# A change to a kernel

A Trainium2 kernel in raw Bass. Each change is traced through the code before it is run; then its result is given, and at the end why.

## The inputs

From the reference program:

~~~python
kernel_name = 'mk_adaln_ffn_d1_seqx_r8_1d7a0b'
~~~

The reference program's inputs, by name, type and shape:

~~~text
x: float32 [8, 128, 256]
cond_2048: float32 [8, 256]
L0_cond_Wq: float32 [128, 128]
L0_cond_Wo: float32 [128, 128]
L0_ffn_gate_w: float32 [32, 256]
L0_ffn_w1: float32 [32, 256, 176]
L0_ffn_w2: float32 [32, 176, 256]
L0_ffn_w3: float32 [32, 256, 176]
L0_ffn_sw1: float32 [256, 352]
L0_ffn_sw2: float32 [352, 256]
L0_ffn_sw3: float32 [256, 352]
~~~

## The kernel

This version passes the check below. Parts that the changes do not touch are left out, as marked.

~~~python
from contextlib import ExitStack
import concourse.bass as bass
from concourse import mybir
F32 = mybir.dt.float32
F32R = mybir.dt.float32r
I32 = mybir.dt.int32
U32 = mybir.dt.uint32
ALU = mybir.AluOpType
ACT = mybir.ActivationFunctionType
AX = mybir.AxisListType
P = 128
NB, D, T = 8, 128, 256
NH, DK = 8, 16
E, TOPK, CAP = 32, 6, 256
INTER, SI = 176, 352
TOK = NB * D
STEPS = NB * NH // 2
ROW = T + E + 1
TRASH = E * CAP
YROWS = TOK + CAP
DV = DK + 1
HL = 32 + NB
HEADW = 112
C_ID, C_UP = 0, 128
C_SEL = 256
C_IOTA = C_SEL + 4 * P
C_SPLIT = C_IOTA + E
C_TRASH = C_SPLIT + 2
C_DIAG = C_TRASH + 1
NCONST = C_DIAG + NB
def wait_apart(engine, signal, value, met, met_value):
    if not isinstance(value, int):
        register = engine.alloc_register()
        engine.reg_add(register, value, 0)
        value = register
    engine.wait_ge(met, met_value)
    engine.wait_ge(signal, value)
def build(nc, x, cond, wq, wo, gate_w, w1, w2, w3, sw1, sw2, sw3, cst, csti, out):
    ctx = ExitStack()
    with ctx:
        def sb(name, shape, dt=F32):
            return ctx.enter_context(nc.sbuf_tensor(name, shape, dt))
        def sem(name):
            return ctx.enter_context(nc.semaphore(name))
        rows_dram = nc.dram_tensor("expert_rows", [TRASH + P, ROW], F32).ap()
        y_dram = [nc.dram_tensor(f"y{i}", [YROWS, T], F32).ap() for i in range(2)]
        ps = ctx.enter_context(nc.psum_tensor("ps", [P, 8, 512], F32))
        X = sb("X", [P, NB, T])
        XFT = sb("XFT", [P, 2, TOK])
        SW13 = sb("SW13", [P, 2, 2, SI])
        SW2 = sb("SW2", [P, 3, T])
        RING = 4
        TAIL = INTER - HEADW
# ... lines 54 to 57 left out
        C = sb("C", [P, NCONST])
        CI = sb("CI", [P, NB + 2], I32)
        IDENT = C[:, C_ID:C_ID + P]
        ZERO = sb("ZERO", [P, T])
        FILL = sb("FILL", [P, 2, ROW])
# ... lines 63 to 76 left out
def attention(nc, sb, sem, ps, x, cond, wq, wo, gate_w, sw1, sw2, sw3, cst, csti,
              rows_dram, y_dram, X, XFT, SW13, SW2, C, CI, IDENT, ZERO, FILL, s_w, s_yzero, load_expert):
    with ExitStack() as ctx:
        def sb(name, shape, dt=F32):
            return ctx.enter_context(nc.sbuf_tensor(name, shape, dt))
        MASKB = sb("MASKB", [P, NB, T])
        XM = sb("XM", [P, NB, T])
        XI = sb("XI", [P, NB, T])
        INVC = sb("INVC", [HL, T])
        INVD = sb("INVD", [HL, NB, T], F32R)
        XV = sb("XV", [P, T])
        COND = sb("COND", [HL, T])
        WQ = sb("WQ", [P, D])
        WO = sb("WO", [P, D])
        WOT = sb("WOT", [P, P])
        GW = sb("GW", [E, T])
        GWT = sb("GWT", [P, 2, E])
        MASKT = sb("MASKT", [P, 2, NB])
        WQT = sb("WQT", [P, D])
        WQR = sb("WQR", [P, 4, 2, 4, DK])
        SEL = sb("SEL", [8, 2, 2, P], F32R)
        UP = sb("UP", [P, P], F32R)
        MASKED = sb("MASKED", [NB, 1])
        XS = sb("XS", [P, HL])
        SV = sb("SV", [HL, 2, 4, 32], F32R)
        HI = sb("HI", [P, 2, T], F32R)
        QA = sb("QA", [P, 4, T], F32R)
        QB = sb("QB", [P, 4, T], F32R)
        VS = sb("VS", [P, 2, NH, DV])
        VP = sb("VP", [P, 2, NH, DV])
        EX = sb("EX", [P, 4, 2, 2, T])
        NEGMAX = sb("NEGMAX", [P, 2, 2])
        NM2 = sb("NM2", [P, 2, 2, 2])
        NMT = sb("NMT", [8, P], F32R)
        U = sb("U", [P, 2, T])
        RDEN = sb("RDEN", [P, 2 * NH, 1])
        CTX = sb("CTX", [P, 2, P])
        CTT = sb("CTT", [P, T])
        PAY = sb("PAY", [P, ROW])
        YT = sb("YT", [P, 2, P])
        LG = sb("LG", [P, E])
        TOP = sb("TOP", [P, 8])
        TOPI = sb("TOPI", [P, 8], U32)
        TOPF = sb("TOPF", [P, 8])
        NTOP = sb("NTOP", [P, 1])
        ESUM = sb("ESUM", [P, 1])
        RSUM = sb("RSUM", [P, 1])
        ES = sb("ES", [P, E])
        ONEH = sb("ONEH", [P, TOPK, E])
        PICK = sb("PICK", [P, TOPK, E])
        CHOSEN = sb("CHOSEN", [P, E], F32R)
        BEFORE = sb("BEFORE", [P, E], F32R)
        ONES = sb("ONES", [P, P], F32R)
        PLACE = sb("PLACE", [P, TOPK])
        FITS = sb("FITS", [P, TOPK])
        SLOTF = sb("SLOTF", [P, TOPK])
        SLOT = sb("SLOT", [P, TOPK], I32)
        s_wload = sem("wq_wo_gate_consts_loaded")
        s_x0 = sem("x_loaded")
        s_mask = sem("mask_loaded")
        s_rowfill = sem("rows_filled")
        s_pre = sem("pool_prepared")
        s_tset = sem("setup_transposed")
        s_eset = sem("setup_copied")
        s_wqr = sem("wq_spread")
        s_xm = sem("x_masked")
        s_xs = sem("x_summed")
        s_svp = sem("masked_v_summed")
        s_sv = sem("masked_v_copied")
        s_invd = sem("mask_inverted")
        s_svl = sem("masked_v_split")
        s_cond = sem("condition_loaded")
# ... lines 149 to 153 left out
        s_vp = sem("v_projected")
        s_hi = sem("high_part_ready")
        s_ab = sem("q_operands_ready")
        s_xv = sem("xv_ready")
# ... lines 158 to 168 left out
        s_wo = sem("out_projected")
        s_y = sem("y_copied")
        s_ytc = sem("yt_copied")
        s_xft = sem("xft_stored")
        s_lg = sem("logits_ready")
        s_top = sem("top_found")
        s_es = sem("router_exp_ready")
# ... lines 176 to 184 left out
        B_PO, B_PJ, B_NM, B_FIN = 4, 5, 6, 7
        def scores(t2):
            return ps[:, 2 * t2:2 * t2 + 2, :]
        block = ctx.enter_context(nc.Block())
        @block.sync
        def _(sp):
            sp.dma_start(WQ[:], wq).then_inc(s_wload, 16)
            sp.dma_start(C[:], cst).then_inc(s_wload, 16)
            sp.dma_start(WO[:], wo).then_inc(s_wload, 16)
            sp.dma_start(GW[:], gate_w).then_inc(s_wload, 16)
            sp.wait_ge(s_zero, 1)
            for n in range(2):
                sp.dma_start(COND[32 * n:32 * n + NB, :], cond).then_inc(s_cond, 16)
            sp.dma_start(CI[:], csti).then_inc(s_wload, 16)
            sp.dma_start(X[:], x.rearrange("b p t -> p b t")).then_inc(s_x0, 16)
            sp.dma_start(MASKB[:].rearrange("p b t -> p (b t)"),
                         cond.rearrange("(a b) t -> a (b t)", a=1).broadcast_to([P, NB * T])).then_inc(s_mask, 16)
            sp.wait_ge(s_pre, 1)
            for k in range(2):
                sp.dma_start(rows_dram[0:TRASH].rearrange("(e k p) c -> k p e c", k=2, p=P)[k],
                             FILL[:, k:k + 1, :].broadcast_to([P, E, ROW])).then_inc(s_rowfill, 16)
            for y in y_dram:
                sp.dma_start(y.rearrange("(n p) t -> p n t", p=P),
                             ZERO[:].unsqueeze(1).broadcast_to([P, YROWS // P, T])).then_inc(s_yzero, 16)
            for i, w in enumerate((sw1, sw3)):
                sp.dma_start(SW13[:, :, i, :], w.rearrange("(k p) n -> p k n", p=P)).then_inc(s_w, 16)
            for i in range(3):
                k = min(P, SI - i * P)
                sp.dma_start(SW2[0:k, i, :], sw2[i * P:i * P + k, :]).then_inc(s_w, 16)
            for e in range(3):
                load_expert(sp, e, e)
        @block.gpsimd
        def _(po):
            nc.gpsimd.memset(COND[:], 0.0).then_inc(s_zero, 1)
            order = [0]
            def link(ins):
                order[0] += 1
                ins.then_inc(s_pool, 1)
                po.wait_ge(s_pool, order[0])
            link(nc.gpsimd.memset(ZERO[:], 0.0))
            link(nc.gpsimd.memset(FILL[:], 0.0))
            po.wait_ge(s_wload, 80)
            nc.gpsimd.tensor_copy(FILL[:, :, ROW - 1], CI[:, NB:NB + 2].bitcast(F32)).then_inc(s_pre, 1)
            po.wait_ge(s_x0, 16)
            po.wait_ge(s_mask, 16)
            nc.gpsimd.tensor_tensor(XM[:, 0:1, :], X[:, 0:1, :], MASKB[:, 0:1, :], ALU.mult).then_inc(s_xm, 1)
            po.wait_ge(s_xm, 1)
            nc.gpsimd.tensor_copy(XV[:], XM[:, 0, :]).then_inc(s_xv, 1)
            nc.gpsimd.memset(ONES[:].bitcast(F32), 1.0)
            nc.gpsimd.memset(BEFORE[:].bitcast(F32), 0.0)
            nc.gpsimd.tensor_tensor(XM[:, 1:NB, :], X[:, 1:NB, :], MASKB[:, 1:NB, :], ALU.mult).then_inc(s_xm, 1)
            po.wait_ge(s_xm, 2)
            po.wait_ge(s_eset, 1)
            def values(b, used):
                po.wait_ge(s_vs, b + 1)
                if used:
                    po.wait_ge(s_pv, 2 * b)
                nc.gpsimd.tensor_copy(VP[:, :, :, DK], MASKT[:, :, bass.ds(b, 1)].broadcast_to([P, 2, NH]))
                nc.gpsimd.tensor_copy(VP[:, :, :, 0:DK].rearrange("p k h d -> p (k h) d"),
                                      VS[:, :, :, 0:DK].rearrange("p k h d -> p (k h) d")).then_inc(s_ve, 1)
            values(0, False)
            po.wait_ge(s_rowfill, 32)
            def batch(b):
                po.wait_ge(s_vp, b)
                nc.gpsimd.tensor_copy(XV[:], XM[:, bass.ds(b, 1), :].rearrange("p a t -> p (a t)")).then_inc(s_xv, 1)
            def keep_features(b):
                po.wait_ge(s_ytc, b + 1)
                nc.gpsimd.tensor_copy(XFT[:, :, bass.ds(b * P, P)], YT[:]).then_inc(s_xft, 1)
            def scatter(b, used):
                if used:
                    po.wait_ge(s_scat, 16 * TOPK * b)
                nc.gpsimd.tensor_copy(PAY[:, ROW - 1:ROW], CI[:, bass.ds(b, 1)].bitcast(F32)).then_inc(s_slot, 1)
                wait_apart(po, s_place, b + 1, s_rowfill, 32)
                nc.gpsimd.tensor_scalar(FITS[:], PLACE[:], float(CAP), None, ALU.is_lt).then_inc(s_slot, 1)
                nc.gpsimd.tensor_scalar(SLOTF[:], TOPF[:, 0:TOPK], float(CAP), C[:, C_TRASH:C_TRASH + 1],
                                        ALU.mult, ALU.subtract).then_inc(s_slot, 1)
                wait_apart(po, s_slot, 7 * b + 3, s_rowfill, 32)
                nc.gpsimd.tensor_tensor(SLOTF[:], SLOTF[:], PLACE[:], ALU.add).then_inc(s_slot, 1)
                wait_apart(po, s_slot, 7 * b + 4, s_rowfill, 32)
                nc.gpsimd.tensor_tensor(SLOTF[:], SLOTF[:], FITS[:], ALU.mult).then_inc(s_slot, 1)
                wait_apart(po, s_slot, 7 * b + 5, s_rowfill, 32)
                nc.gpsimd.tensor_scalar(SLOT[:], SLOTF[:], C[:, C_TRASH:C_TRASH + 1], None, ALU.add).then_inc(s_slot, 1)
                wait_apart(po, s_rs, b + 1, s_rowfill, 32)
                nc.gpsimd.tensor_scalar(PAY[:, T:T + E], ES[:], RSUM[:, 0:1], None, ALU.mult).then_inc(s_slot, 1)
                wait_apart(po, s_slot, 7 * b + 7, s_rowfill, 32)
                for k in range(TOPK):
                    po.indirect_dma_start(out=rows_dram, out_offset=bass.IndirectOffsetOnAxis(ap=SLOT[:, k:k + 1], axis=0),
                                          in_=PAY[:], in_offset=None).then_inc(s_scat, 16)
            batch(1)
            batch(2)
            values(1, True)
            keep_features(0)
            batch(3)
            values(2, True)
            scatter(0, False)
            keep_features(1)
            with po.Fori(3, NB - 1) as b:
                batch(b + 1)
                values(b, True)
                scatter(b - 2, True)
                keep_features(b - 1)
            values(NB - 1, True)
            scatter(NB - 3, True)
            keep_features(NB - 2)
            scatter(NB - 2, True)
            keep_features(NB - 1)
            scatter(NB - 1, True)
            po.wait_ge(s_scat, 16 * TOPK * NB)
        @block.tensor
        def _(pe):
            pe.wait_ge(s_wload, 80)
            pe.wait_ge(s_cond, 32)
            nc.tensor.transpose(ps[:, B_PJ, 0:P], WQ[:], IDENT)
            for k in range(2):
                nc.tensor.transpose(ps[:, B_PJ, P + k * E:P + (k + 1) * E], GW[:, k * P:(k + 1) * P], C[0:E, C_ID:C_ID + E])
            for k in range(2):
                nc.tensor.transpose(ps[:, B_PJ, 192 + k * NB:192 + (k + 1) * NB], COND[0:NB, k * P:(k + 1) * P],
                                    C[0:NB, C_ID:C_ID + NB])
            nc.tensor.transpose(ps[:, B_PJ, 256:256 + P], WO[:], IDENT).then_inc(s_tset, 1)
            def project(b, half):
                for i in range(2):
                    ins = nc.tensor.matmul(ps[:, B_PJ, i * T:(i + 1) * T],
                                           WQR[:, 2 * half + i].rearrange("p h r d -> p (h r d)"),
                                           XM[:, bass.ds(b, 1), :].rearrange("p a t -> p (a t)"), start=True, stop=True)
                ins.then_inc(s_pj, 1)
            def project_v(b):
                pe.wait_ge(s_xv, b + 1)
                for k in range(2):
                    ins = nc.tensor.matmul(ps[:, B_PJ, k * P:(k + 1) * P], XV[:, k * P:(k + 1) * P], WQT[:],
                                           start=True, stop=True)
                ins.then_inc(s_vp, 1)
            def score(b, j, free):
                if free:
                    pe.wait_ge(s_ex, 4 * b + j - 1)
                if j in (0, 2):
                    pe.wait_ge(s_ab, 2 * b + 1 + j // 2)
                for hh in range(2):
                    for k in range(2):
                        ins = nc.tensor.matmul(scores(j % 2)[:, hh, k * T:(k + 1) * T],
                                               QA[64 * hh:64 * hh + 64, j, k * P:(k + 1) * P],
                                               QB[64 * hh:64 * hh + 64, j, :], start=(k == 0), stop=False,
                                               skip_group_check=True)
                ins.then_inc(s_sc, 1)
# ... lines 328 to 335 left out
            def weigh(b, g, po_used):
                pe.wait_ge(s_ex, 4 * b + 2 * g + 2)
                if g == 0:
                    pe.wait_ge(s_ve, b + 1)
                    if po_used:
                        pe.wait_ge(s_u, b)
                    for n in range(2):
                        nc.tensor.matmul(ps[:, B_PO, n * T:(n + 1) * T], SV[:, n].rearrange("p i d -> p (i d)"),
                                         INVD[:, bass.ds(b, 1), :].rearrange("p a n -> p (a n)"),
                                         start=(n == 0), stop=False, skip_group_check=True)
                for k in range(2):
                    for i in range(4):
                        h = 4 * g + i
                        ins = nc.tensor.matmul(ps[32 * i:32 * i + DV, B_PO, g * T:(g + 1) * T], VP[:, k, h, :],
                                               EX[:, h // 2, h % 2, k, :], start=False, stop=(k == 1),
                                               skip_group_check=True)
                ins.then_inc(s_pv, 1)
            def turn_max(b, j):
                pe.wait_ge(s_nm, 4 * b + j + 1)
                nc.tensor.transpose(ps[0:8, B_NM, 0:P], NM2[:].rearrange("p k r h -> p (k r h)"), IDENT).then_inc(s_nt, 1)
            def turn_sums(b, used):
                if used:
# ... lines 358 to 363 left out
            def turn_context(b):
                pe.wait_ge(s_ct, b + 1)
                for q in range(2):
                    ins = nc.tensor.transpose(ps[:, B_FIN, q * P:(q + 1) * P], CTX[:, q, :], IDENT)
                ins.then_inc(s_ctt, 1)
# ... lines 369 to 372 left out
                                           start=True, stop=True)
                ins.then_inc(s_wo, 1)
            def logits(b):
                pe.wait_ge(s_ytc, b + 1)
                for k in range(2):
                    ins = nc.tensor.transpose(ps[:, B_FIN, E + k * P:E + (k + 1) * P], YT[:, k, :], IDENT)
                for k in range(2):
                    ins = nc.tensor.matmul(ps[:, B_FIN, 0:E], YT[:, k, :], GWT[:, k, :], start=(k == 0), stop=(k == 1))
                ins.then_inc(s_lg, 1)
            def count(b):
                pe.wait_ge(s_ch, b + 1)
                pe.wait_ge(s_y, b + 1)
                nc.tensor.matmul(ps[:, B_FIN, 0:E], UP[:], CHOSEN[:], start=True, stop=False)
                nc.tensor.matmul(ps[:, B_FIN, 0:E], ONES[:], BEFORE[:], start=False, stop=True).then_inc(s_ct2, 1)
            def step(b, j, has_prev, has_prev2, has_next, first=False):
                if j < 3:
                    score(b, j + 1, has_prev or j > 0)
                elif has_next:
                    score(b + 1, 0, True)
                shift(b, j)
                if j == 0 and has_prev2:
                    logits(b - 2)
                if j == 3 and has_prev:
                    turn_context(b - 1)
                if j == 2:
                    weigh(b, 0, has_prev)
                if j == 0 and has_prev:
                    weigh(b - 1, 1, True)
                if j == 0 and has_next:
                    pe.wait_ge(s_ab, 2 * b + 2)
                    project_v(b + 1)
                if j == 1:
                    if has_prev2:
                        count(b - 2)
                    if has_next:
                        pe.wait_ge(s_vs, b + 2)
                        project(b + 1, 0)
                if j == 2 and has_prev:
                    turn_sums(b - 1, has_prev2)
                if j == 3:
                    if has_next:
                        pe.wait_ge(s_ab, 2 * b + 3)
                        project(b + 1, 1)
                    if has_prev:
                        out_project(b - 1)
                if j < 3:
                    turn_max(b, j + 1)
                elif has_next:
                    turn_max(b + 1, 0)
            pe.wait_ge(s_wqr, 3)
            pe.wait_ge(s_xm, 1)
            project(0, 0)
            pe.wait_ge(s_ab, 1)
            project(0, 1)
            pe.wait_ge(s_xm, 2)
            pe.wait_ge(s_eset, 2)
            score(0, 0, False)
            turn_max(0, 0)
            pe.wait_ge(s_ab, 2)
            project_v(0)
            pe.wait_ge(s_xs, 1)
            nc.tensor.matmul(ps[0:HL, B_FIN, 0:P], XS[:], WQT[:], start=True, stop=True).then_inc(s_svp, 1)
            pe.wait_ge(s_svl, 1)
            for j in range(4):
                step(0, j, False, False, True, first=True)
            for j in range(4):
# ... lines 439 to 455 left out
        def _(act):
            act.wait_ge(s_tset, 1)
            nc.scalar.activation(WQT[:], ps[:, B_PJ, 0:P], ACT.Copy).then_inc(s_wqr, 1)
            nc.scalar.activation(MASKT[:].rearrange("p k b -> p (k b)"), ps[:, B_PJ, 192:192 + 2 * NB], ACT.Copy).then_inc(s_eset, 1)
            nc.scalar.activation(GWT[:].rearrange("p k b -> p (k b)"), ps[:, B_PJ, P:P + 2 * E], ACT.Copy)
            nc.scalar.activation(WOT[:], ps[:, B_PJ, 256:256 + P], ACT.Copy).then_inc(s_wqr, 1)
            nc.scalar.activation(UP[:], C[:, C_UP:C_UP + P], ACT.Copy)
            nc.scalar.activation(SEL[:].rearrange("p q h n -> p (q h n)"), C[0:8, C_SEL:C_SEL + 4 * P], ACT.Copy).then_inc(s_eset, 1)
            def high(b, half, first=False):
                act.wait_ge(s_pj, 2 * b + 1 + half)
                if not first:
                    act.wait_ge(s_ab, 2 * b + half)
                nc.scalar.activation(HI[:].rearrange("p i t -> p (i t)"), ps[:, B_PJ, :], ACT.Copy).then_inc(s_hi, 1)
            def negmax(b, j):
                act.wait_ge(s_nt, 4 * b + j + 1)
                nc.scalar.activation(NMT[:], ps[0:8, B_NM, 0:P], ACT.Copy).then_inc(s_nc, 1)
            def exps(b, j, used):
                act.wait_ge(s_sh, 4 * b + j + 1)
                if used:
                    act.wait_ge(s_pv, 2 * b - 1 + j // 2)
                nc.scalar.activation(EX[:, j].rearrange("p h k t -> p h (k t)"), scores(j % 2), ACT.Exp,
                                     scale=float(DK) ** -0.5).then_inc(s_ex, 1)
            def values(b, used=True):
                act.wait_ge(s_vp, b + 1)
                if used:
                    act.wait_ge(s_ve, b)
                nc.scalar.activation(VS[:, :, :, 0:DK].rearrange("p k h d -> p (k h) d"),
                                     ps[:, B_PJ, 0:2 * P].rearrange("p (k h d) -> p (k h) d", k=2, h=NH),
                                     ACT.Copy).then_inc(s_vs, 1)
            def keep_sums(b, used):
                act.wait_ge(s_pv, 2 * b + 2)
                if used:
                    act.wait_ge(s_ut, b)
                nc.scalar.activation(U[:].rearrange("p g t -> p (g t)"), ps[:, B_PO, :], ACT.Copy).then_inc(s_u, 1)
            def keep_context(b):
                act.wait_ge(s_ctt, b + 1)
                nc.scalar.activation(CTT[:], ps[:, B_FIN, 0:T], ACT.Copy).then_inc(s_ctc, 1)
            def keep_y(b, used):
                act.wait_ge(s_wo, b + 1)
                if used:
                    act.wait_ge(s_xft, b)
                nc.scalar.activation(YT[:].rearrange("p k n -> p (k n)"), ps[:, B_FIN, T:2 * T], ACT.Copy).then_inc(s_ytc, 1)
            def keep_logits(b, used):
                act.wait_ge(s_lg, b + 1)
                if used:
                    act.wait_ge(s_ch, b)
                nc.scalar.activation(LG[:], ps[:, B_FIN, 0:E], ACT.Copy).then_inc(s_lgc, 1)
                if used:
                    act.wait_ge(s_scat, 16 * TOPK * b)
                nc.scalar.activation(PAY[:, 0:T], ps[:, B_FIN, E:E + T], ACT.Copy).then_inc(s_y, 1)
            def router_exp(b, used):
                act.wait_ge(s_top, b + 1)
                if used:
                    act.wait_ge(s_slot, 7 * b)
                nc.scalar.activation(ES[:], LG[:], ACT.Exp, bias=NTOP[:], accum_out=ESUM[:]).then_inc(s_es, 1)
            def step(b, j, has_prev, has_prev2, has_next, first=False):
                if j == 1 and has_next:
                    values(b + 1)
                if j == 3 and has_prev:
                    keep_context(b - 1)
                exps(b, j, has_prev)
                if j == 0 and has_prev:
                    keep_sums(b - 1, has_prev2)
                if j == 0 and has_prev2:
                    keep_logits(b - 2, not first)
                if j == 3 and has_next:
                    high(b + 1, 1)
                if j < 3:
                    negmax(b, j + 1)
                elif has_next:
                    negmax(b + 1, 0)
                if j == 0 and has_prev2:
                    router_exp(b - 2, not first)
                if j == 1 and has_next:
                    high(b + 1, 0)
                if j == 3 and has_prev:
                    keep_y(b - 1, has_prev2)
            high(0, 0, True)
            high(0, 1)
            negmax(0, 0)
            values(0, False)
            act.wait_ge(s_svp, 1)
            nc.scalar.activation(SV[:, :, :, 0:DK].rearrange("p g i d -> p (g i) d"),
                                 ps[0:HL, B_FIN, 0:P].rearrange("p (h d) -> p h d", h=NH), ACT.Copy).then_inc(s_sv, 1)
            for j in range(4):
                step(0, j, False, False, True, first=True)
            for j in range(4):
# ... lines 543 to 558 left out
        def _(dve):
            state = {"base": 0, "k": 0}
            def link(ins, apart=False):
                state["k"] += 1
                ins.then_inc(s_dve, 1)
                if apart:
                    wait_apart(dve, s_dve, state["base"] + state["k"], s_mask, 16)
                else:
                    dve.wait_ge(s_dve, state["base"] + state["k"])
            dve.wait_ge(s_wqr, 1)
            nc.vector.tensor_copy(WQR[:].rearrange("p j h r d -> p (j h) r d"),
                                  WQT[:].rearrange("p (h d) -> p h d", h=NH).unsqueeze(2).broadcast_to([P, NH, 4, DK])
                                  ).then_inc(s_wqr, 1)
            def operands(b, half, used):
                dve.wait_ge(s_hi, 2 * b + 1 + half)
                if used:
                    dve.wait_ge(s_sc, 4 * b - 2 + 2 * half)
                q = ps[:, B_PJ, :].rearrange("p (i t) -> p i t", i=2)
                for n, dst in enumerate((QA, QB)):
                    ins = nc.vector.scalar_tensor_tensor(
                        out=dst[:, 2 * half:2 * half + 2, :], in0=HI[:].bitcast(F32),
                        scalar=C[:, C_SPLIT + n:C_SPLIT + n + 1], in1=q, op0=ALU.mult, op1=ALU.add)
                ins.then_inc(s_ab, 1)
            def negmax(b, j, used):
                dve.wait_ge(s_sc, 4 * b + j + 1)
                link(nc.vector.tensor_reduce(NEGMAX[:], scores(j % 2).rearrange("p h (k t) -> p h k t", k=2),
                                             AX.X, ALU.max, negate=True))
                nm = NEGMAX[:].rearrange("p h k -> p k h")
                if used:
                    dve.wait_ge(s_nt, 4 * b + j)
                link(nc.vector.tensor_copy(NM2[:, :, 0, :].bitcast(F32R), nm))
                nc.vector.tensor_tensor(NM2[:, :, 1, :], nm, NM2[:, :, 0, :], ALU.subtract).then_inc(s_nm, 1)
            def context(b, used):
                dve.wait_ge(s_ut, b + 1)
                sums = ps[:, B_FIN, :].rearrange("p (n d) -> p n d", d=32)
                link(nc.vector.reciprocal(RDEN[:], sums[:, :, DK:DV]))
                if used:
                    dve.wait_ge(s_ctt, b)
                nc.vector.tensor_tensor(CTX[:].rearrange("p q (h d) -> p (q h) d", d=DK), sums[:, :, 0:DK],
                                        RDEN[:].broadcast_to([P, 2 * NH, DK]), ALU.mult).then_inc(s_ct, 1)
            def choose(b, used):
                if used:
                    dve.wait_ge(s_slot, 7 * b)
                wait_apart(dve, s_lgc, b + 1, s_mask, 16)
                link(nc.vector.max(TOP[:], LG[:]))
                nc.vector.tensor_scalar(NTOP[:], TOP[:, 0:1], -1.0, None, ALU.mult).then_inc(s_top, 1)
                link(nc.vector.max_index(TOPI[:], TOP[:], LG[:]))
                link(nc.vector.tensor_copy(TOPF[:], TOPI[:]))
                link(nc.vector.tensor_tensor(ONEH[:], C[:, C_IOTA:C_IOTA + E].unsqueeze(1).broadcast_to([P, TOPK, E]),
                                             TOPF[:, 0:TOPK].unsqueeze(2).broadcast_to([P, TOPK, E]), ALU.is_equal))
                with nc.allow_low_precision(reason="zeros and ones"):
                    nc.vector.tensor_reduce(CHOSEN[:], ONEH[:].rearrange("p k e -> p e k"), AX.X, ALU.add).then_inc(s_ch, 1)
            def place(b):
                dve.wait_ge(s_ct2, b + 1)
                link(nc.vector.tensor_tensor(PICK[:], ONEH[:], ps[:, B_FIN, 0:E].unsqueeze(1).broadcast_to([P, TOPK, E]),
                                             ALU.mult))
                nc.vector.tensor_tensor(BEFORE[:], BEFORE[:].bitcast(F32), CHOSEN[:].bitcast(F32), ALU.add)
                nc.vector.tensor_reduce(PLACE[:], PICK[:], AX.X, ALU.add).then_inc(s_place, 1)
                dve.wait_ge(s_es, b + 1)
                nc.vector.reciprocal(RSUM[:], ESUM[:]).then_inc(s_rs, 1)
            def step(b, j, has_prev, has_prev2, has_next, first=False):
                if j < 3:
                    negmax(b, j + 1, True)
                elif has_next:
                    negmax(b + 1, 0, True)
                if j == 0 and has_prev2:
                    choose(b - 2, not first)
                if j == 1 and has_prev2:
                    place(b - 2)
                if j == 2 and has_next:
                    operands(b + 1, 0, True)
                if j == 2 and has_prev:
                    context(b - 1, has_prev2)
                if j == 3 and has_next:
                    operands(b + 1, 1, True)
            operands(0, 0, False)
            operands(0, 1, False)
            negmax(0, 0, False)
            link(nc.vector.memset(XS[:], 0.0))
            link(nc.vector.memset(SV[:].bitcast(F32), 0.0))
            dve.wait_ge(s_xm, 2)
            link(nc.vector.tensor_tensor(XI[:], X[:], XM[:], ALU.subtract))
            link(nc.vector.tensor_reduce(XS[:, 0:NB], XI[:], AX.X, ALU.add))
            nc.vector.tensor_copy(XS[:, 32:HL], XS[:, 0:NB]).then_inc(s_xs, 1)
            dve.wait_ge(s_cond, 32)
            link(nc.vector.tensor_scalar(INVC[:], COND[:], -1.0, 1.0, ALU.mult, ALU.add))
            nc.vector.tensor_tensor(INVD[:], INVC[:].unsqueeze(1).broadcast_to([HL, NB, T]),
                                    C[0:HL, C_DIAG:C_DIAG + NB].unsqueeze(2).broadcast_to([HL, NB, T]), ALU.mult)
            link(nc.vector.tensor_reduce(MASKED[:], INVC[0:NB, :], AX.X, ALU.add))
            nc.vector.tensor_copy(SV[0:NB, :, :, DK:DV].rearrange("p g i d -> p (g i) d"),
                                  MASKED[:].unsqueeze(1).broadcast_to([NB, NH, 1])).then_inc(s_invd, 1)
            dve.wait_ge(s_sv, 1)
            low = SV[32:HL, :, :, 0:DK].rearrange("p g i d -> p (g i) d")
            nc.vector.tensor_tensor(low, ps[32:HL, B_FIN, 0:P].rearrange("p (h d) -> p h d", h=NH), low.bitcast(F32),
                                    ALU.subtract).then_inc(s_svl, 1)
            for j in range(4):
                step(0, j, False, False, True, first=True)
            for j in range(4):
# ... lines 657 to 673 left out
PER_BATCH = 14
def experts(nc, sb, sem, ps, rows_dram, y_dram, X, XFT, SW13, SW2, W1, W3, W2A, W2B, C, CI, IDENT,
            s_w, s_ew, s_yzero, load_expert, out):
    TAIL = INTER - HEADW
    NG = 3
    GW_ = [min(P, SI - i * P) for i in range(NG)]
    CH = TOK // T
    with ExitStack() as ctx:
        def sb(name, shape, dt=F32):
            return ctx.enter_context(nc.sbuf_tensor(name, shape, dt))
        RING = len(W1)
        XB = [sb(f"XB{i}", [P, 2, ROW]) for i in range(RING)]
        META = [sb(f"META{i}", [P, 2, 2]) for i in range(RING)]
        XT = [sb(f"XT{i}", [P, 2, CAP]) for i in range(2)]
        SG = [sb(f"SG{i}", [P, 2, CAP]) for i in range(2)]
        HA = [sb(f"HA{i}", [P, CAP]) for i in range(2)]
        HB = [sb(f"HB{i}", [TAIL, CAP]) for i in range(2)]
        O = [sb(f"O{i}", [P, 2, T]) for i in range(RING)]
        SGS = [sb(f"SGS{i}", [P, T]) for i in range(2)]
        HS = sb("HS", [P, NG, T])
        YS = sb("YS", [P, 2, NB, T])
# ... lines 695 to 713 left out
        B_UP, B_T, B_DN = 0, 4, 6
        block = ctx.enter_context(nc.Block())
        @block.sync
        def _(sp):
            def load_rows(e, m):
                sp.dma_start(XB[m][:], rows_dram[bass.ds(e * CAP, CAP)].rearrange("(k p) c -> p k c", p=P)).then_inc(s_xb[m], 16)
            for e in range(3):
                load_rows(e, e)
            load_rows(3, 3)
            load_expert(sp, 3, 3)
            with sp.Fori(0, (E - 4) // 4) as i:
                for m in range(4):
                    sp.wait_ge(s_meta, 4 * i + m + 1)
                    sp.wait_ge(s_tr, 4 * i + m + 1)
                    load_rows(4 * i + m + 4, m)
                    sp.wait_ge(s_dn, 4 * i + m + 1)
                    load_expert(sp, 4 * i + m + 4, m)
            for par in range(2):
                sp.wait_ge(s_acc[par], 16 * E)
            for n in range(2):
                sp.dma_start(YS[:, n], y_dram[n][0:TOK].rearrange("(b p) t -> p b t", p=P)).then_inc(s_yl, 16)
            for n in range(2):
                sp.wait_ge(s_fin, n + 1)
                h = NB // 2
                sp.dma_start(out[n * h:(n + 1) * h].rearrange("b p t -> p b t"), X[:, n * h:(n + 1) * h, :]).then_inc(s_out, 16)
            sp.wait_ge(s_out, 32)
        @block.gpsimd
        def _(po):
            po.wait_ge(s_yzero, 32)
            def add(e, m, par, used):
                if used:
                    wait_apart(po, s_acc[par], 16 * (e - m) + 32 * (m // 2), s_yzero, 32)
                wait_apart(po, s_o, e + 1, s_yzero, 32)
                for k in range(2):
                    po.indirect_dma_start(out=y_dram[par], out_offset=bass.IndirectOffsetOnAxis(
                        ap=META[m][:, k, 1:2].bitcast(I32), axis=0), in_=O[m][:, k, :], in_offset=None,
                        compute_op=ALU.add).then_inc(s_acc[par], 16)
            for e in range(4):
                add(e, e, e % 2, e >= 2)
            with po.Fori(1, E // 4) as i:
                for m in range(4):
                    add(4 * i + m, m, m % 2, True)
            for par in range(2):
                po.wait_ge(s_acc[par], 16 * E)
        @block.tensor
        def _(pe):
# ... lines 760 to 825 left out
        @block.scalar
        def _(act):
            with act.Fori(0, CH) as c:
                for i in range(NG):
                    act.wait_ge(s_sup, NG * c + i + 1)
                    if i == 2:
                        act.wait_ge(s_sh, NG * c + 1)
                    nc.scalar.activation(SGS[i % 2][0:GW_[i], :], ps[0:GW_[i], B_UP + 2 * (i % 2), 0:T], ACT.Silu).then_inc(s_ssg, 1)
            def rows(e, m, used):
                act.wait_ge(s_tr, e + 1)
                if used:
                    act.wait_ge(s_up, e - 1)
                nc.scalar.activation(XT[m % 2][:].rearrange("p k n -> p (k n)"), ps[:, B_T + m % 2, :], ACT.Copy).then_inc(s_xt, 1)
            def silu(e, m, used):
                act.wait_ge(s_up, e + 1)
                if used:
                    act.wait_ge(s_h, e - 1)
                nc.scalar.activation(SG[m % 2][:].rearrange("p k n -> p (k n)"), ps[:, B_UP + 2 * (m % 2), :], ACT.Silu).then_inc(s_sg, 1)
            rows(0, 0, False)
            rows(1, 1, False)
            silu(0, 0, False)
            rows(2, 2, True)
            silu(1, 1, False)
            rows(3, 3, True)
            silu(2, 2, True)
            with act.Fori(0, (E - 4) // 4) as i:
                for m in range(4):
                    rows(4 * i + m + 4, m, True)
                    silu(4 * i + m + 3, (m + 3) % 4, True)
            silu(E - 1, 3, True)
        @block.vector
        def _(dve):
            with dve.Fori(0, CH) as c:
                for i in range(NG):
                    dve.wait_ge(s_ssg, NG * c + i + 1)
                    nc.vector.tensor_tensor(HS[0:GW_[i], i, :], SGS[i % 2][0:GW_[i], :], ps[0:GW_[i], B_UP + 2 * (i % 2) + 1, 0:T],
                                            ALU.mult).then_inc(s_sh, 1)
                dve.wait_ge(s_sdn, c + 1)
                xc = X[:, bass.ds(c * 2, 2), :]
                nc.vector.tensor_tensor(xc, xc, ps[:, B_DN:B_DN + 2, 0:T], ALU.add).then_inc(s_res, 1)
            def meta(e, m, used):
                dve.wait_ge(s_xb[m], 16 * (e // 4) + 16 if isinstance(e, int) else (e - m) * 4 + 16)
                if used:
                    dve.wait_ge(s_acc[m % 2], 16 * (e - m) - 32 + 32 * (m // 2))
                nc.vector.tensor_copy(META[m][:, :, 1:2], XB[m][:, :, ROW - 1:ROW])
                nc.vector.tensor_copy(META[m][:, :, 0:1], XB[m][:, :, bass.ds(e + T, 1)]).then_inc(s_meta, 1)
            def hidden(e, m):
                dve.wait_ge(s_sg, e + 1)
                b0 = B_UP + 2 * (m % 2)
                nc.vector.tensor_tensor(HA[m % 2][:], SG[m % 2][:, 0, :], ps[:, b0 + 1, 0:CAP], ALU.mult)
                nc.vector.tensor_tensor(HB[m % 2][:], SG[m % 2][0:TAIL, 1, :], ps[64:64 + TAIL, b0, CAP:2 * CAP],
                                        ALU.mult).then_inc(s_h, 1)
            def weighted(e, m):
                dve.wait_ge(s_dn, e + 1)
                dve.wait_ge(s_meta, e + 1)
                for st in range(2):
                    ins = nc.vector.tensor_scalar(O[m][:, st, :], ps[:, B_DN + m % 2, st * T:(st + 1) * T],
                                                  META[m][:, st, 0:1], None, ALU.mult)
                ins.then_inc(s_o, 1)
            meta(0, 0, False)
            meta(1, 1, False)
            hidden(0, 0)
            meta(2, 2, False)
            hidden(1, 1)
            weighted(0, 0)
            meta(3, 3, False)
            hidden(2, 2)
            weighted(1, 1)
            with dve.Fori(0, (E - 4) // 4) as i:
                for m in range(4):
                    hidden(4 * i + m + 3, (m + 3) % 4)
                    weighted(4 * i + m + 2, (m + 2) % 4)
                    meta(4 * i + m + 4, m, True)
            hidden(E - 1, 3)
            weighted(E - 2, 2)
            weighted(E - 1, 3)
            dve.wait_ge(s_yl, 32)
            h = NB // 2
            dve.wait_ge(s_res, CH)
            for n in range(2):
                half = slice(n * h, (n + 1) * h)
                nc.vector.tensor_tensor(YS[:, 0, half, :], YS[:, 0, half, :], YS[:, 1, half, :], ALU.add).then_inc(s_final_chain, 1)
                dve.wait_ge(s_final_chain, n + 1)
                nc.vector.tensor_tensor(X[:, half, :], X[:, half, :], YS[:, 0, half, :], ALU.add).then_inc(s_fin, 1)
_INS = ["x", "cond_2048", "L0_cond_Wq", "L0_cond_Wo", "L0_ffn_gate_w", "L0_ffn_w1", "L0_ffn_w2", "L0_ffn_w3",
# ... lines 911 to 930 left out
def kernel(**inputs):
# ... lines 932 to 938 left out
    for name, a in zip(_INS + ["constants", "token_numbers"], given):
        arrays[f"in_{name}"] = a
        args.append(nc.dram_tensor(f"in_{name}", a.shape, _mybir.dt.from_np(a.dtype), kind="ExternalInput").ap())
    out = nc.dram_tensor("out_0", (NB, D, T), _mybir.dt.float32, kind="ExternalOutput").ap()
# ... lines 943 to 946 left out
~~~

## The check

Each version is built for the chip and then run in the instruction-level simulator with its race detector on. The run must end, and the outputs must be finite and agree with the reference within bounds. A version can fail by a data race, a semaphore race, a deadlock, NaN or inf, wrong values, a read of memory that it has not written, or a refusal by the build. The simulator fills memory that was never written with NaN and refuses most reads of bytes that still belong to an earlier tile.

## Change 1, to the kernel above

~~~diff
--- before.py
+++ after.py
@@ -132,6 +132,7 @@
         SLOTF = sb("SLOTF", [P, TOPK])
         SLOT = sb("SLOT", [P, TOPK], I32)
         s_wload = sem("wq_wo_gate_consts_loaded")
+        s_first = sem("x_and_mask_of_batch_0_loaded")
         s_x0 = sem("x_loaded")
         s_mask = sem("mask_loaded")
         s_rowfill = sem("rows_filled")
@@ -140,6 +141,8 @@
         s_eset = sem("setup_copied")
         s_wqr = sem("wq_spread")
         s_xm = sem("x_masked")
+        s_invc = sem("mask_subtracted")
+        s_xi = sem("masked_x_ready")
         s_xs = sem("x_summed")
         s_svp = sem("masked_v_summed")
         s_sv = sem("masked_v_copied")
@@ -169,7 +172,7 @@
         s_wo = sem("out_projected")
         s_y = sem("y_copied")
         s_ytc = sem("yt_copied")
-        s_xft = sem("xft_stored")
+        s_xft = sem("xft_copied")
         s_lg = sem("logits_ready")
         s_top = sem("top_found")
         s_es = sem("router_exp_ready")
@@ -190,15 +193,17 @@
         def _(sp):
             sp.dma_start(WQ[:], wq).then_inc(s_wload, 16)
             sp.dma_start(C[:], cst).then_inc(s_wload, 16)
+            sp.dma_start(X[:, 0, :], x[0]).then_inc(s_first, 16)
+            sp.dma_start(MASKB[:, 0, :], cond[0:1, :].broadcast_to([P, T])).then_inc(s_first, 16)
             sp.dma_start(WO[:], wo).then_inc(s_wload, 16)
             sp.dma_start(GW[:], gate_w).then_inc(s_wload, 16)
             sp.wait_ge(s_zero, 1)
             for n in range(2):
                 sp.dma_start(COND[32 * n:32 * n + NB, :], cond).then_inc(s_cond, 16)
             sp.dma_start(CI[:], csti).then_inc(s_wload, 16)
-            sp.dma_start(X[:], x.rearrange("b p t -> p b t")).then_inc(s_x0, 16)
-            sp.dma_start(MASKB[:].rearrange("p b t -> p (b t)"),
-                         cond.rearrange("(a b) t -> a (b t)", a=1).broadcast_to([P, NB * T])).then_inc(s_mask, 16)
+            sp.dma_start(X[:, 1:NB, :], x[1:NB].rearrange("b p t -> p b t")).then_inc(s_x0, 16)
+            sp.dma_start(MASKB[:, 1:NB, :].rearrange("p b t -> p (b t)"),
+                         cond.rearrange("(a b) t -> a (b t)", a=1)[:, T:NB * T].broadcast_to([P, (NB - 1) * T])).then_inc(s_mask, 16)
             sp.wait_ge(s_pre, 1)
             for k in range(2):
                 sp.dma_start(rows_dram[0:TRASH].rearrange("(e k p) c -> k p e c", k=2, p=P)[k],
@@ -225,15 +230,11 @@
             link(nc.gpsimd.memset(FILL[:], 0.0))
             po.wait_ge(s_wload, 80)
             nc.gpsimd.tensor_copy(FILL[:, :, ROW - 1], CI[:, NB:NB + 2].bitcast(F32)).then_inc(s_pre, 1)
+            nc.gpsimd.memset(ONES[:].bitcast(F32), 1.0)
+            nc.gpsimd.memset(BEFORE[:].bitcast(F32), 0.0)
             po.wait_ge(s_x0, 16)
             po.wait_ge(s_mask, 16)
-            nc.gpsimd.tensor_tensor(XM[:, 0:1, :], X[:, 0:1, :], MASKB[:, 0:1, :], ALU.mult).then_inc(s_xm, 1)
-            po.wait_ge(s_xm, 1)
-            nc.gpsimd.tensor_copy(XV[:], XM[:, 0, :]).then_inc(s_xv, 1)
-            nc.gpsimd.memset(ONES[:].bitcast(F32), 1.0)
-            nc.gpsimd.memset(BEFORE[:].bitcast(F32), 0.0)
             nc.gpsimd.tensor_tensor(XM[:, 1:NB, :], X[:, 1:NB, :], MASKB[:, 1:NB, :], ALU.mult).then_inc(s_xm, 1)
-            po.wait_ge(s_xm, 2)
             po.wait_ge(s_eset, 1)
             def values(b, used):
                 po.wait_ge(s_vs, b + 1)
@@ -243,13 +244,12 @@
                 nc.gpsimd.tensor_copy(VP[:, :, :, 0:DK].rearrange("p k h d -> p (k h) d"),
                                       VS[:, :, :, 0:DK].rearrange("p k h d -> p (k h) d")).then_inc(s_ve, 1)
             values(0, False)
+            po.wait_ge(s_xm, 2)
+            nc.gpsimd.tensor_tensor(XI[:], X[:], XM[:], ALU.subtract).then_inc(s_xi, 1)
+            po.wait_ge(s_invc, 1)
+            nc.gpsimd.tensor_tensor(INVD[:], INVC[:].unsqueeze(1).broadcast_to([HL, NB, T]),
+                                    C[0:HL, C_DIAG:C_DIAG + NB].unsqueeze(2).broadcast_to([HL, NB, T]), ALU.mult).then_inc(s_invd, 1)
             po.wait_ge(s_rowfill, 32)
-            def batch(b):
-                po.wait_ge(s_vp, b)
-                nc.gpsimd.tensor_copy(XV[:], XM[:, bass.ds(b, 1), :].rearrange("p a t -> p (a t)")).then_inc(s_xv, 1)
-            def keep_features(b):
-                po.wait_ge(s_ytc, b + 1)
-                nc.gpsimd.tensor_copy(XFT[:, :, bass.ds(b * P, P)], YT[:]).then_inc(s_xft, 1)
             def scatter(b, used):
                 if used:
                     po.wait_ge(s_scat, 16 * TOPK * b)
@@ -270,24 +270,15 @@
                 for k in range(TOPK):
                     po.indirect_dma_start(out=rows_dram, out_offset=bass.IndirectOffsetOnAxis(ap=SLOT[:, k:k + 1], axis=0),
                                           in_=PAY[:], in_offset=None).then_inc(s_scat, 16)
-            batch(1)
-            batch(2)
             values(1, True)
-            keep_features(0)
-            batch(3)
             values(2, True)
             scatter(0, False)
-            keep_features(1)
             with po.Fori(3, NB - 1) as b:
-                batch(b + 1)
                 values(b, True)
                 scatter(b - 2, True)
-                keep_features(b - 1)
             values(NB - 1, True)
             scatter(NB - 3, True)
-            keep_features(NB - 2)
             scatter(NB - 2, True)
-            keep_features(NB - 1)
             scatter(NB - 1, True)
             po.wait_ge(s_scat, 16 * TOPK * NB)
         @block.tensor
@@ -373,7 +364,7 @@
                                            start=True, stop=True)
                 ins.then_inc(s_wo, 1)
             def logits(b):
-                pe.wait_ge(s_ytc, b + 1)
+                pe.wait_ge(s_xft, b + 1)
                 for k in range(2):
                     ins = nc.tensor.transpose(ps[:, B_FIN, E + k * P:E + (k + 1) * P], YT[:, k, :], IDENT)
                 for k in range(2):
@@ -394,6 +385,12 @@
                     logits(b - 2)
                 if j == 3 and has_prev:
                     turn_context(b - 1)
+                if not has_prev and j == 1:
+                    pe.wait_ge(s_xs, 1)
+                    nc.tensor.matmul(ps[0:HL, B_FIN, 0:P], XS[:], WQT[:], start=True, stop=True).then_inc(s_svp, 1)
+                if not has_prev and j == 2:
+                    pe.wait_ge(s_svl, 1)
+                    pe.wait_ge(s_invd, 1)
                 if j == 2:
                     weigh(b, 0, has_prev)
                 if j == 0 and has_prev:
@@ -424,15 +421,11 @@
             project(0, 0)
             pe.wait_ge(s_ab, 1)
             project(0, 1)
-            pe.wait_ge(s_xm, 2)
             pe.wait_ge(s_eset, 2)
             score(0, 0, False)
             turn_max(0, 0)
             pe.wait_ge(s_ab, 2)
             project_v(0)
-            pe.wait_ge(s_xs, 1)
-            nc.tensor.matmul(ps[0:HL, B_FIN, 0:P], XS[:], WQT[:], start=True, stop=True).then_inc(s_svp, 1)
-            pe.wait_ge(s_svl, 1)
             for j in range(4):
                 step(0, j, False, False, True, first=True)
             for j in range(4):
@@ -475,6 +468,13 @@
                     act.wait_ge(s_pv, 2 * b - 1 + j // 2)
                 nc.scalar.activation(EX[:, j].rearrange("p h k t -> p h (k t)"), scores(j % 2), ACT.Exp,
                                      scale=float(DK) ** -0.5).then_inc(s_ex, 1)
+            def turned_x(b):
+                act.wait_ge(s_vp, b)
+                nc.scalar.activation(XV[:], XM[:, bass.ds(b, 1), :].rearrange("p a t -> p (a t)"), ACT.Copy).then_inc(s_xv, 1)
+            def masked_sums():
+                act.wait_ge(s_svp, 1)
+                nc.scalar.activation(SV[:, :, :, 0:DK].rearrange("p g i d -> p (g i) d"),
+                                     ps[0:HL, B_FIN, 0:P].rearrange("p (h d) -> p h d", h=NH), ACT.Copy).then_inc(s_sv, 1)
             def values(b, used=True):
                 act.wait_ge(s_vp, b + 1)
                 if used:
@@ -492,9 +492,9 @@
                 nc.scalar.activation(CTT[:], ps[:, B_FIN, 0:T], ACT.Copy).then_inc(s_ctc, 1)
             def keep_y(b, used):
                 act.wait_ge(s_wo, b + 1)
-                if used:
-                    act.wait_ge(s_xft, b)
                 nc.scalar.activation(YT[:].rearrange("p k n -> p (k n)"), ps[:, B_FIN, T:2 * T], ACT.Copy).then_inc(s_ytc, 1)
+                nc.scalar.activation(XFT[:, :, bass.ds(b * P, P)], ps[:, B_FIN, T:2 * T].rearrange("p (k n) -> p k n", k=2),
+                                     ACT.Copy).then_inc(s_xft, 1)
             def keep_logits(b, used):
                 act.wait_ge(s_lg, b + 1)
                 if used:
@@ -509,6 +509,8 @@
                     act.wait_ge(s_slot, 7 * b)
                 nc.scalar.activation(ES[:], LG[:], ACT.Exp, bias=NTOP[:], accum_out=ESUM[:]).then_inc(s_es, 1)
             def step(b, j, has_prev, has_prev2, has_next, first=False):
+                if j == 0 and has_next:
+                    turned_x(b + 1)
                 if j == 1 and has_next:
                     values(b + 1)
                 if j == 3 and has_prev:
@@ -518,6 +520,8 @@
                     keep_sums(b - 1, has_prev2)
                 if j == 0 and has_prev2:
                     keep_logits(b - 2, not first)
+                if j == 1 and has_next:
+                    high(b + 1, 0)
                 if j == 3 and has_next:
                     high(b + 1, 1)
                 if j < 3:
@@ -526,17 +530,15 @@
                     negmax(b + 1, 0)
                 if j == 0 and has_prev2:
                     router_exp(b - 2, not first)
-                if j == 1 and has_next:
-                    high(b + 1, 0)
                 if j == 3 and has_prev:
                     keep_y(b - 1, has_prev2)
+                if j == 1 and not has_prev:
+                    masked_sums()
             high(0, 0, True)
             high(0, 1)
             negmax(0, 0)
             values(0, False)
-            act.wait_ge(s_svp, 1)
-            nc.scalar.activation(SV[:, :, :, 0:DK].rearrange("p g i d -> p (g i) d"),
-                                 ps[0:HL, B_FIN, 0:P].rearrange("p (h d) -> p h d", h=NH), ACT.Copy).then_inc(s_sv, 1)
+            act.wait_ge(s_xm, 2)
             for j in range(4):
                 step(0, j, False, False, True, first=True)
             for j in range(4):
@@ -565,6 +567,10 @@
                     wait_apart(dve, s_dve, state["base"] + state["k"], s_mask, 16)
                 else:
                     dve.wait_ge(s_dve, state["base"] + state["k"])
+            dve.wait_ge(s_first, 32)
+            nc.vector.tensor_tensor(XM[:, 0, :], X[:, 0, :], MASKB[:, 0, :], ALU.mult).then_inc(s_xm, 1)
+            dve.wait_ge(s_xm, 1)
+            nc.vector.tensor_copy(XV[:], XM[:, 0, :]).then_inc(s_xv, 1)
             dve.wait_ge(s_wqr, 1)
             nc.vector.tensor_copy(WQR[:].rearrange("p j h r d -> p (j h) r d"),
                                   WQT[:].rearrange("p (h d) -> p h d", h=NH).unsqueeze(2).broadcast_to([P, NH, 4, DK])
@@ -616,41 +622,44 @@
                 nc.vector.tensor_reduce(PLACE[:], PICK[:], AX.X, ALU.add).then_inc(s_place, 1)
                 dve.wait_ge(s_es, b + 1)
                 nc.vector.reciprocal(RSUM[:], ESUM[:]).then_inc(s_rs, 1)
+            def x_sums():
+                dve.wait_ge(s_xi, 1)
+                link(nc.vector.tensor_reduce(XS[:, 0:NB], XI[:], AX.X, ALU.add))
+                nc.vector.tensor_copy(XS[:, 32:HL], XS[:, 0:NB]).then_inc(s_xs, 1)
+            def low_sums():
+                dve.wait_ge(s_sv, 1)
+                low = SV[32:HL, :, :, 0:DK].rearrange("p g i d -> p (g i) d")
+                nc.vector.tensor_tensor(low, ps[32:HL, B_FIN, 0:P].rearrange("p (h d) -> p h d", h=NH), low.bitcast(F32),
+                                        ALU.subtract).then_inc(s_svl, 1)
             def step(b, j, has_prev, has_prev2, has_next, first=False):
                 if j < 3:
                     negmax(b, j + 1, True)
                 elif has_next:
                     negmax(b + 1, 0, True)
+                if j == 0 and not has_prev:
+                    x_sums()
+                if j == 1 and not has_prev:
+                    low_sums()
                 if j == 0 and has_prev2:
                     choose(b - 2, not first)
                 if j == 1 and has_prev2:
                     place(b - 2)
-                if j == 2 and has_next:
+                if j == 1 and has_next:
                     operands(b + 1, 0, True)
                 if j == 2 and has_prev:
                     context(b - 1, has_prev2)
                 if j == 3 and has_next:
                     operands(b + 1, 1, True)
+            dve.wait_ge(s_cond, 32)
+            link(nc.vector.tensor_scalar(INVC[:], COND[:], -1.0, 1.0, ALU.mult, ALU.add))
+            link(nc.vector.memset(SV[:].bitcast(F32), 0.0))
+            link(nc.vector.memset(XS[:], 0.0))
+            link(nc.vector.tensor_reduce(MASKED[:], INVC[0:NB, :], AX.X, ALU.add))
+            nc.vector.tensor_copy(SV[0:NB, :, :, DK:DV].rearrange("p g i d -> p (g i) d"),
+                                  MASKED[:].unsqueeze(1).broadcast_to([NB, NH, 1])).then_inc(s_invc, 1)
             operands(0, 0, False)
             operands(0, 1, False)
             negmax(0, 0, False)
-            link(nc.vector.memset(XS[:], 0.0))
-            link(nc.vector.memset(SV[:].bitcast(F32), 0.0))
-            dve.wait_ge(s_xm, 2)
-            link(nc.vector.tensor_tensor(XI[:], X[:], XM[:], ALU.subtract))
-            link(nc.vector.tensor_reduce(XS[:, 0:NB], XI[:], AX.X, ALU.add))
-            nc.vector.tensor_copy(XS[:, 32:HL], XS[:, 0:NB]).then_inc(s_xs, 1)
-            dve.wait_ge(s_cond, 32)
-            link(nc.vector.tensor_scalar(INVC[:], COND[:], -1.0, 1.0, ALU.mult, ALU.add))
-            nc.vector.tensor_tensor(INVD[:], INVC[:].unsqueeze(1).broadcast_to([HL, NB, T]),
-                                    C[0:HL, C_DIAG:C_DIAG + NB].unsqueeze(2).broadcast_to([HL, NB, T]), ALU.mult)
-            link(nc.vector.tensor_reduce(MASKED[:], INVC[0:NB, :], AX.X, ALU.add))
-            nc.vector.tensor_copy(SV[0:NB, :, :, DK:DV].rearrange("p g i d -> p (g i) d"),
-                                  MASKED[:].unsqueeze(1).broadcast_to([NB, NH, 1])).then_inc(s_invd, 1)
-            dve.wait_ge(s_sv, 1)
-            low = SV[32:HL, :, :, 0:DK].rearrange("p g i d -> p (g i) d")
-            nc.vector.tensor_tensor(low, ps[32:HL, B_FIN, 0:P].rearrange("p (h d) -> p h d", h=NH), low.bitcast(F32),
-                                    ALU.subtract).then_inc(s_svl, 1)
             for j in range(4):
                 step(0, j, False, False, True, first=True)
             for j in range(4):
~~~

### Trace

1. The diff, in order.
- Semaphores: `s_first`, `s_invc`, `s_xi` are new; `s_xft` gets a new string.
- SP: X and MASKB load as batch 0 (`s_first`) and batches 1 to 7 (`s_x0`, `s_mask`).
- Pool: loses the batch-0 multiply, the XV copies, the XFT copies and one `s_xm` wait. The ONES and BEFORE memsets move earlier; XI and INVD arrive.
- PE: `logits` waits on `s_xft`; the XS matmul into B_FIN moves into step(0,1), and the `s_svl` wait into step(0,2), where a wait `s_invd` 1 is added. The wait `s_xm` 2 goes.
- ACT: `turned_x`, `masked_sums` and the XFT copy in `keep_y` arrive; `high(b + 1, 0)` moves earlier; a wait `s_xm` 2 is added.
- DVE: takes XM batch 0 and the first XV; INVC, SV, XS and MASKED setup moves earlier; `x_sums` and `low_sums` go into step 0; the first operands move to j=1.

2. Do the split loads cover X and MASKB? Batch 0 fills `X[:, 0, :]` and T columns of MASKB. The rest fills 1:NB with `[:, T:NB * T]`, which is 7*256 columns. The two parts are disjoint and complete. DVE waits `s_first` 32, the sum of both DMAs, so no partial count can satisfy it. Covered.

3. `s_xm`, increments first. Two engines now raise it:
- DVE: `dve.wait_ge(s_first, 32)`, then `XM[:, 0, :]` with `.then_inc(s_xm, 1)`.
- Pool: `po.wait_ge(s_x0, 16)`, `po.wait_ge(s_mask, 16)`, then `XM[:, 1:NB, :]` with `.then_inc(s_xm, 1)`.

In the earlier version both increments were Pool's, with `po.wait_ge(s_xm, 1)` between them, so value 1 meant batch 0.

4. Does anything order Pool's increment after DVE's? Before it Pool passes its memset links, `s_wload` 80, `s_x0` 16 and `s_mask` 16. All of these are raised by SP's DMAs or by Pool itself. SP's DMAs up to there depend only on `s_zero`, which Pool raises. None depends on DVE or on `s_first`. The small batch-0 DMAs are issued ahead of the large ones, but the Trainium skill's page on DMA says that completion is not FIFO per issuing engine. Its semaphore count lands when the data of that transfer lands. Whatever order they land in, `s_x0`/`s_mask` 16 says nothing of DVE's multiply. Nothing orders the two increments.

5. Which waits take the value 1? On DVE, `dve.wait_ge(s_xm, 1)` guards `tensor_copy(XV[:], XM[:, 0, :])`. On PE, `pe.wait_ge(s_xm, 1)` guards `project(0, 0)`, which reads XM batch 0. If Pool raises first, the value is 1 while DVE's multiply is still in flight; DVE's wait then passes and the copy may read XM before its writer has finished. The skill's Vector page warns that the same-engine flush does not make a read after a write safe, so queue order does not stand in for the wait. PE's earlier `s_wqr` 3 needs DVE's WQR copy, which is queued behind that same ambiguous wait, so it does not identify the increment either. A wait that either of two unordered increments can meet is left open here.

6. The other uses of `s_xm` ask for 2: Pool before XI, and ACT before its steps. Two needs both increments, whichever comes first, so those are sound. XI reads X batch 0, covered through DVE's completed multiply.

7. Does `s_xv` suffer the same? DVE raises it once. ACT's `turned_x(1)` first waits `s_vp` 1, and `project_v(0)` raises that after `s_xv` 1. ACT's raise is therefore ordered after DVE's, and XV is overwritten only after its matmul has read it. That chain holds for b = 2 and 7 as well, through `s_vp` b.

8. Is there a cycle in step 0? PE step(0,1) waits `s_xs` 1. DVE's `x_sums`, after `negmax(0,1)`, waits `s_xi`. Pool reaches XI after `values(0)`, which needs `s_vs` 1 from ACT's early `values(0, False)`. The matmul raises `s_svp`, then PE waits `s_vs` 2, which ACT gives at j=1, and project(1,0) meets `high(1,0)`. PE's `turn_max(0,2)` needs DVE `negmax(0,2)`, placed ahead of `low_sums`. ACT's `negmax(0,2)` then leads to `masked_sums`, `s_sv`, `low_sums`, `s_svl`, and PE step 2. Nothing printed loops.

9. The moved operands: operands(1,0) at j=1 waits `s_hi` 3 and `s_sc` 2, so scores 0 and 1 have read slots 0 and 1; scores 2 and 3 use slots 2 and 3. For b=5, operands(6,0) waits `s_sc` 22, which covers score(5,1). HI's second write waits `s_ab` 3. Sound.

10. INVD and SV. DVE links INVC before MASKED and raises `s_invc` at the end; Pool waits for it, then writes INVD. C was awaited through `s_wload` 80. The Pool operands are all SBUF. PE's `s_invd` also carries the DK columns of SV through `s_invc`. The SV memset precedes ACT's writes through `s_xs` and `s_svp`. B_FIN is read by ACT, then by DVE behind `s_sv`; its next PE writer follows `s_svl`.

11. XFT in `keep_y`: ACT reads B_FIN after `s_wo`, and `logits` writes B_FIN after `s_xft` b+1. YT for batch b is overwritten after `s_wo` b+1, and that out_project sits at step(b+1,3), after logits(b-1) at step(b+1,0). For the removed PE wait, project(1,0) is covered: `s_vs` 2 follows `s_vp` 2, `s_xv` 2 and ACT's `s_xm` 2. The last trips' calls are partly left out and decide nothing here.

12. Weighing: deadlock, bank reuse and buffer reuse close on the printed lines. The one open place is `s_xm` at value 1, raised by DVE or Pool with no order between them. The ambiguity exists on every schedule, whereas an actual early read of XM batch 0 needs the large loads and Pool to win, which is unlikely timing since DVE's inputs are small. The forecast is therefore a semaphore race reported on `s_xm`, ahead of the data race on XM that would follow from it.

Verdict before the run: it fails with a semaphore race (chance of passing: 9 in 100).

### Result

The version failed with a semaphore race.

~~~text
SemaphoreRace: Pool (I-102) increments semaphore 115:x_masked from 1 to 2 and is not ordered after DVE (I-1246)'s wait for it >= 1, which can be met by DVE (I-1244) (incremented it to 1) and also by this update: on hardware the wait may pass after either.
~~~

## Trying a fix

Steps 3 to 5 found this: I-1246 is DVE's XV copy behind its wait for 1, I-1244 DVE's batch-0 multiply, I-102 Pool's multiply of batches 1 to 7. Pool must wait for `s_xm` 1 first; that also covers PE's wait for 1.

~~~diff
--- before.py
+++ after.py
@@ -235,4 +235,5 @@
             po.wait_ge(s_x0, 16)
             po.wait_ge(s_mask, 16)
+            po.wait_ge(s_xm, 1)
             nc.gpsimd.tensor_tensor(XM[:, 1:NB, :], X[:, 1:NB, :], MASKB[:, 1:NB, :], ALU.mult).then_inc(s_xm, 1)
             po.wait_ge(s_eset, 1)
~~~

Only DVE's increment can meet Pool's new wait, so Pool's increment follows the one that the DVE and PE waits counted. DVE's multiply needs only `s_first` 32, so no cycle arises. The other printed counters with two writers, `s_wqr` and `s_xv`, are chained. What remains is a second fault hidden behind the first, in the moved setup, the XFT copy or the left-out loop bodies with their `s_dve` base. Chance of passing: 83 in 100.

The patched version passed the check.

The run confirms that Pool's wait closes the reported race and that no second fault shows in the simulator; the patched version was not run on a chip. It cures the fault, but gives up the overlap of Pool's multiply with DVE's, an order that the data do not need; a separate semaphore for batch 0 would keep it. The forecast's "are chained" is false of `s_wqr`: ACT's second increment and DVE's are unordered, harmless because the waits printed ask for 1 and 3.

## Why change 1 failed

The message rests on this rule, of which it names only the first half: an increment that a wait did not count, but that can meet it in place of those it counted, must be ordered after that wait, or after the increments that it counted. Before the change Pool made both increments of `s_xm`, with `po.wait_ge(s_xm, 1)` between them, so the value 1 always meant batch 0. The patched version restores that order across the two engines.

On a chip the harm is possible: if Pool's increment comes first, DVE may copy batch 0 while its own multiply is unfinished, and the Trainium skill's VectorE page says the pipeline flush does not make a same-engine read-after-write safe. Not run.

The trace in hindsight. The forecast was right, and steps 3 and 4 with step 5's account of DVE's wait decided it. Step 5 is wrong about PE: `s_wqr` 3 needs DVE's WQR copy, which DVE runs after its batch-0 multiply. DVE finishes in order, as the kernel assumes wherever only the last of several writes signals (`operands` does), so PE's wait comes after DVE's increment, and `project(0, 0)` was covered. Step 8's finding of no cycle agrees with the pass of the patched version, whose one new wait needs only DVE's first multiply. Step 12's further data race on XM was not reported; it would follow from the same ambiguous wait, which the patched version closes by holding Pool's increment back until DVE's has come.

To carry over. When a change moves one of two increments of a semaphore to another engine, check every wait on the lower value: unless the second increment is ordered after the first or after that wait, the value no longer says which half is ready. Make one of these orders hold, or give each producer its own semaphore.
